# A change to a kernel

A Trainium2 kernel in raw Bass. Each change is traced through the code before it is run; then its result is given, and at the end why.

## The inputs

From the reference program:

~~~python
kernel_name = 'mk_early_fusion_d1_tok_img256_r4_0eaefa'
~~~

The reference program's inputs, by name, type and shape:

~~~text
x: float32 [16, 3, 224, 224]
txt: float32 [16, 32, 64]
L0_tok_W_embed: float32 [192, 64]
L0_tok_b_embed: float32 [64]
L0_tok_W_gcn: float32 [3, 64, 64]
L0_tok_b_gcn: float32 [3, 64]
L0_tok_W_out: float32 [64, 64]
L0_tok_b_out: float32 [64]
L0_tok_edge_index: int32 [2, 3024]
L0_attn_Wqkv: float32 [64, 192]
L0_attn_Wout: float32 [64, 64]
L0_attn_bout: float32 [64]
L0_attn_gamma: float32 [64]
L0_attn_beta: float32 [64]
L0_ffn_gate_w: float32 [64, 16]
L0_ffn_gate_b: float32 [16]
L0_ffn_w1: float32 [16, 64, 128]
L0_ffn_b1: float32 [16, 128]
L0_ffn_w2: float32 [16, 128, 64]
L0_ffn_b2: float32 [16, 64]
L0_ffn_gamma: float32 [64]
L0_ffn_beta: float32 [64]
~~~

## The kernel

This version passes the check below. Parts that the changes do not touch are left out, as marked.

~~~python
from contextlib import ExitStack
import math
import numpy as np
import concourse.bass as bass
from concourse import mybir
from concourse.alu_op_type import AluOpType as ALU
ACT = mybir.ActivationFunctionType
AX = mybir.AxisListType
F32 = mybir.dt.float32
F16 = mybir.dt.float16
BF16 = mybir.dt.bfloat16
I32 = mybir.dt.int32
GRID, PATCH, CH = 28, 8, 3
NODES = GRID * GRID
D = 64
TXT = 32
SEQ = NODES + TXT
IMAGES = 16
PAIRS = IMAGES // 2
HEADS, DH = 8, 8
TB = 112
NB = NODES // TB
TOK = SEQ // HEADS
NC = SEQ // TOK
LASTIMG = NODES - (NC - 1) * TOK
HALF = NODES // 2
RUN = PATCH // 2
KE = 2 * 2 * CH * PATCH
LAYERS = 3
EXPERTS, FF = 16, 128
GROUP = 4 * TOK
TMPS = 3
STEPS = 4 * EXPERTS
UNITS = STEPS // 2
PER = UNITS // 4
RING = 4
QUARTERS = UNITS // 2
TURNS = tuple(t for u in range(UNITS)
              for t in ((("unit", u), ("fold", (u // PER - 1) % 4)) if u % PER == 1 else (("unit", u),)))
REACH = GRID
EPS = 1e-5
SCALE = float(D) ** -0.5
TINY = 2.0 ** -60
HUGE = 3.0e38
def window(t):
    return max(0, TB * t - REACH), min(NODES, TB * (t + 1) + REACH)
GRAPH = (
# ... lines 48 to 53 left out
PIXELS = tuple(("pixels", "act", k, 40 + 3 * k) for k in range(2 * RUN))
ATTENTION = (
# ... lines 56 to 83 left out
WEIGHTS = (
# ... lines 85 to 89 left out
def build(nc, x, txt, W_embed, b_embed, W_gcn, b_gcn, W_out, b_out, edges, Wqkv, Wout, bout, ga, ba,
          gate_w, gate_b, w1, b1, w2, b2, gf, bf, c_ident, c_iota, c_mask, c_pos, gates_d, out):
    E = edges.shape[1]
    EP = 126
    EC = E // EP
    assert EP * EC == E
    with ExitStack() as ctx:
        def sb(name, shape, dt=F32):
            return ctx.enter_context(nc.sbuf_tensor(name, shape, dt))
        def sem(name):
            return ctx.enter_context(nc.semaphore(name))
        F = ctx.enter_context(nc.psum_tensor("front", [128, 4, 512], F32))
        T = ctx.enter_context(nc.psum_tensor("expert_ps", [128, 4, 512], F32))
        Z, O = T[:, 0:2], T[:, 2:4]
# ... lines 104 to 113 left out
        wk = sb("wk", [128, 128])
        wq = sb("wq", [128, 128])
        wv = sb("wv", [128, 128])
        wvT = sb("wvT", [128, 128])
        watt = sb("watt", [128, 128])
        wmean = sb("wmean", [128, 3])
        bg_rows = sb("bg_rows", [LAYERS, 2, D])
        bg = sb("bg", [128, LAYERS])
        btok = sb("btok", [TOK, D])
        batt = sb("batt", [TOK, D])
        ga_b = sb("ga_b", [TOK, D])
        ba_b = sb("ba_b", [TOK, D])
        gf_b = sb("gf_b", [TOK, D])
        bf_b = sb("bf_b", [TOK, D])
        gateb = sb("gateb", [TOK, EXPERTS])
        rev = sb("rev", [TOK, EXPERTS])
        mhalf = sb("mhalf", [128, 2 * NC])
        gw = sb("gw", [128, EXPERTS])
        gwr = sb("gwr", [128, 2, EXPERTS])
        gw3 = sb("gw3", [128, 3, EXPERTS], BF16)
        w1max = sb("w1max", [FF, EXPERTS])
        w1pow = sb("w1pow", [FF, EXPERTS])
        w1inv = sb("w1inv", [FF, EXPERTS])
        b1n = sb("b1n", [EXPERTS, FF])
        b1s = sb("b1s", [FF, EXPERTS])
        w2s = sb("w2s", [FF, EXPERTS, D])
        b2n = sb("b2n", [PER, 2 * D])
        b2p = sb("b2p", [128, PER])
        fold2 = sb("fold2", [128, D])
        adj = sb("adj", [TB, NB, NODES])
        eidx = sb("eidx", [EP, 2, EC], I32)
        ef = sb("ef", [EP, 2, EC])
        shared = [[sb("shared_0", [128, EC * NODES]), 0], [sb("shared_1", [128, 10216]), 0]]
        alone = []
        def carve(area, shape, dt=F32):
            n = int(np.prod(shape[1:])) * (4 if dt == F32 else 2) // 4
            v = area[0][0:shape[0], area[1]:area[1] + n]
            area[1] += n
            if dt != F32:
                v = v.bitcast(dt)
            names = "abcde"[:len(shape) - 1]
            return v.rearrange(f"p ({' '.join(names)}) -> p {' '.join(names)}", **dict(zip(names, shape[1:])))
        def over(shape, dt=F32):
            n = int(np.prod(shape[1:])) * (4 if dt == F32 else 2) // 4
            for area in shared:
                if area[1] + n <= area[0].shape[1]:
                    return carve(area, shape, dt)
            alone.append(sb(f"alone_{len(alone)}", shape, dt))
            return alone[-1]
# ... lines 163 to 173 left out
        ones16 = sb("ones16", [EP, TB], BF16)
        ones = sb("ones", [TB, TB])
        reach = sb("reach", [EP, EC + 1])
        far_max = sb("far_max", [1, 1])
# ... lines 178 to 183 left out
        X = over([TB, NB, 2 * D])
        H = over([128, NODES])
# ... lines 186 to 195 left out
        ET = over([128, NC, TOK])
# ... lines 197 to 204 left out
        lg = over([TOK, 2 * NC, EXPERTS])
        lg2 = over([TOK, 2 * NC, EXPERTS])
        hit = over([TOK, 2, 2 * NC, EXPERTS])
        ohot = over([TOK, 2, 2 * NC, EXPERTS])
        tv = sb("tv", [TOK, 10, 2 * NC])
# ... lines 210 to 212 left out
        x2T = over([128, 2, 2, SEQ], F16)
        gate = over([TOK, 4, 2, PER, 4])
        hid = over([FF, 4, GROUP])
        gb = over([2 * D, RING, 2, GROUP])
# ... lines 217 to 245 left out
        s_cen = sem("output_weights_centred")
        s_degs = sem("degree_sums")
        s_deg = sem("degrees")
        s_diag = sem("degree_diagonals")
        s_dsrc = sem("source_roots")
        s_ddiag = sem("roots_on_diagonals")
        s_dinv_ps = sem("roots_spread")
        s_dinv = sem("target_roots")
        s_reach = sem("edge_reach")
        s_reachT = sem("edge_reach_turned")
        s_far = sem("far_edges_known")
        s_cnt = sem("edge_counts")
        s_adj = sem("adjacency")
        s_half = sem("exponent_set")
        s_b2 = sem("expert_biases_turned")
        s_fold2 = sem("fold_matrix_set")
        counts = {
            "x_in": 192, "pixels": 2 * RUN, "txt_in": 32, "embedded": 2, "mixed": 4, "nodes": 6,
            "aggregated": 6, "graph": 6, "tokens_ps": 2, "tokens": 3, "stat": 7, "centred": 2, "squared": 3,
            "variance": 3, "rstd": 3, "normed": 3, "x1_turned": 2, "x1T_ready": 2, "keys_ps": 1, "kmax": 1,
            "kexp": 1, "keys_turned": 2, "keys_ready": 2, "kx_ps": 1, "kx_ready": 1, "kq_ps": 1, "kq_ready": 2,
            "vkq_ps": 1, "vkq_ready": 1, "heads_ps": 2, "heads_a": 1, "heads_b": 1, "heads_turned": 2,
            "zT_ready": 2, "attn_ps": 2, "attn": 2, "gam": 1, "hbeta": 1, "hres": 1, "x2_parts": 2, "x2_turned": 2, "x2T_ready": 2,
            "logits_ps": 2, "top2": 16, "top2b": 1, "top2_exp": 1, "gates": 5, "gates_turned": 1, "gates_ready": 1, "gates_out": 16,
            "hidden_ps": STEPS, "hidden": STEPS, "spread_0": 128, "spread_1": 128, "spread_2": 128, "spread_3": 128,
            "outputs_ps": UNITS, "gated": UNITS, "added": UNITS - 4,
            "fold_ps": 4, "summed": 4, "f_stat": 2, "f_squared": 2, "f_variance": 2, "f_rstd": 2,
            "f_normed": 2, "f_gamma": 2, "f_beta": 1, "final": 2, "stored": 32,
        }
        sems = {k: sem("s_" + k) for k in counts}
        def after(eng, name, p, k):
            v = p * counts[name] + k
            if isinstance(v, int) and v <= 0:
                return
            eng.wait_ge(sems[name], v)
        def bc(ap, n):
            return ap.unsqueeze(2).to_broadcast([ap.shape[0], ap.shape[1], n])
        def rows(ap, g):
            return ap.unsqueeze(1).to_broadcast([ap.shape[0], g, ap.shape[1]])
        def flat(ap):
            return ap.rearrange("p c b d -> p (c b) d")
        def bank16(i):
            return F[:, i, :].bitcast(F16)
        block = ctx.enter_context(nc.Block())
        @block.sync
        def _(sp):
            def row_bc(dst, src, n):
                return sp.dma_start(dst[0:TOK, :], src.partition_broadcast(TOK))
# ... lines 294 to 296 left out
            def load_image_part(p, part):
                sh, b, c = part // 6, part // 3 % 2, part % 3
                src = x[bass.ds(2 * p + b, 1)].rearrange("o c (i h) w -> (o c) h i w", h=PATCH)
                r = PATCH * (CH * (2 * sh + b) + c)
                sp.dma_start(xt[r:r + PATCH, :, 0:GRID * PATCH - RUN * sh], src[c, :, :, RUN * sh:]
                             ).then_inc(sems["x_in"], 16)
# ... lines 303 to 331 left out
            def load_text(p):
                after(sp, "hbeta", p, 0)
                after(sp, "centred", p, 1 - 2)
                for b in range(2):
                    sp.dma_start(hL[LASTIMG:TOK, NC - 1, b, :], txt[bass.ds(2 * p + b, 1)].rearrange("o t d -> (o t) d")
                                 ).then_inc(sems["txt_in"], 16)
            def store(p, b):
                after(sp, "final", p, b + 1)
                sp.dma_start(out[bass.ds(2 * p + b, 1)].rearrange("o (c t) d -> (o t) c d", t=TOK), fin[:, b]
                             ).then_inc(sems["stored"], 16)
            def spread(p, par, k):
                if k < RING:
                    after(sp, "gated", p - 1, UNITS - 2 * RING + 2 * k + 2)
                else:
                    after(sp, "gated", p, 2 * (k - RING) + 2)
                g, u = k // 4, 2 * (k % 4)
                for e in range(2):
                    r = 64 * (g % 2) + 32 * e + 4 * u
                    src = gates_d[par, g // 2, r:r + 8].rearrange("r t -> (r t)")
                    sp.dma_start(gb[D * e:D * (e + 1), k % RING].rearrange("p u t -> p (u t)"),
                                 src.partition_broadcast(D)).then_inc(sems[f"spread_{k % RING}"], 16)
            def body(ahead, front, par, ffn, fpar, tail, last=False):
# ... lines 354 to 367 left out
                if front is not None:
                    after(sp, "gates_ready", front, 1)
                    sp.dma_start(gates_d[par].rearrange("b r t -> r b t"), gT[:]).then_inc(sems["gates_out"], 16)
                    after(sp, "gates_out", front, 16)
                    for k in range(RING):
# ... lines 373 to 381 left out
            def put(steps, step, n, p, par):
                for what, where, idx, slot in steps:
                    if where == name and slot == n:
                        step(what, idx, p, par)
# ... lines 386 to 407 left out
        NW = 2 * 7 + 8
        @block.tensor
        def _(pe):
            mm, tr = pe.matmul, pe.transpose
            def embed(p, idx):
                after(pe, "pixels", p, RUN * (idx + 1))
                if idx == 0:
                    after(pe, "tokens", p, 0)
                for t in range(4 * idx, min(4 * idx + 4, NB)):
                    for w in range(RUN):
                        m = mm(F[0:TB, idx, 128 * (t % 4):128 * (t % 4 + 1)], px[:, w, TB * t:TB * (t + 1)],
                               wemb[:, w, :], start=(w == 0), stop=(w == RUN - 1))
                m.then_inc(sems["embedded"], 1)
# ... lines 421 to 453 left out
            def count(q, t, n0, n1, inc):
                if q >= 4:
                    pe.wait_ge(s_adj, inc * (q - 3))
                bank = (Z if q % 4 < 2 else O)[0:TB, q % 2, :]
                s0, s1 = max(n0, TB * t), min(n1, TB * (t + 1))
                for j in range(EC):
                    m = mm(bank[:, 0:n1 - n0], hot[:, 0, j, TB * t:TB * (t + 1)], hot[:, 1, j, n0:n1],
                           start=(j == 0), stop=(j == EC - 1), skip_group_check=True)
                    if j == 0 and s0 < s1:
                        mm(bank[:, s0 - n0:s1 - n0], identb[:], identb[:, s0 - TB * t:s1 - TB * t],
                           start=False, stop=False, skip_group_check=True)
                m.then_inc(s_cnt, inc)
# ... lines 466 to 476 left out
            tr(F[:, 3, 320:336], b1n[:], ident[0:EXPERTS, 0:EXPERTS])
            tr(F[:, 3, 336:336 + PER], b2n[:], ident[0:PER, 0:PER]).then_inc(s_turn, 1)
            def setup_step(what, idx, p, par):
                if what == "w1_turn":
                    pe.wait_ge(s_adj, 2 * NB)
                    for e in range(EXPERTS):
                        t = tr(Z[:, e // 8, D * (e % 8):D * (e % 8 + 1)], w1n[:, e, :], ident[0:D, 0:D])
                    t.then_inc(s_w1t, 1)
                elif what == "w1_back":
                    pe.wait_ge(s_w1c, 6)
                    for e in range(EXPERTS):
                        dst = (O if idx == 0 else Z)[:, e // 8, :].bitcast(F16)
                        t = tr(dst[:, FF * (e % 8):FF * (e % 8 + 1)], w1T[:, idx, e].rearrange("f u k -> f (u k)"),
                               ident16[:])
                    t.then_inc(s_w1p, 1)
            def front_step(what, idx, p, par):
# ... lines 493 to 544 left out
                elif what == "kx":
                    after(pe, "keys_ready", p, 2)
                    for c in range(NC):
                        m = mm(F[:, 2, 0:128], x1[:, c].rearrange("p b d -> p (b d)"), Ek[:, c, :],
                               start=(c == 0), stop=(c == NC - 1))
                    m.then_inc(sems["kx_ps"], 1)
                elif what == "kq":
                    after(pe, "kx_ready", p, 1)
                    mm(F[:, 3, 0:128], kx[:], wq[:], start=True, stop=True).then_inc(sems["kq_ps"], 1)
                elif what == "vkq":
                    after(pe, "kq_ready", p, 2)
                    mm(F[:, 2, 0:128], wvT[:], kq[:], start=True, stop=True).then_inc(sems["vkq_ps"], 1)
                elif what == "heads":
                    after(pe, "vkq_ready", p, 1)
                    for t in range(NC):
                        m = mm(F[0:TOK, 2 + t // 4, 128 * (t % 4):128 * (t % 4 + 1)], x1T[:, t, :], vkq[:],
                               start=True, stop=True)
                        if t % 4 == 3:
                            m.then_inc(sems["heads_ps"], 1)
# ... lines 564 to 571 left out
                elif what == "attn_out":
# ... lines 573 to 575 left out
                    for hp in range(HEADS):
                        m = mm(F[0:TOK, 2 + hp // 4, 128 * (hp % 4):128 * (hp % 4 + 1)], zT[:, hp, :], watt[:],
                               start=True, stop=True)
                        if hp % 4 == 3:
                            m.then_inc(sems["attn_ps"], 1)
                elif what == "x2_turn":
                    after(pe, "x2_parts", p, 2)
                    for b in range(2):
                        for c in range(NC):
                            t = tr(bank16(2 + b)[:, TOK * c:TOK * (c + 1)], x2s[:, c, b].rearrange("p u d -> p (u d)"),
                                   ident16[0:TOK, 0:TOK])
                        t.then_inc(sems["x2_turned"], 1)
                elif what == "logits":
                    after(pe, "x2T_ready", p, 2)
                    if isinstance(p, int) and p == 0:
                        pe.wait_ge(s_gw, 5)
                    for b in range(2):
                        for c in range(NC):
                            m = mm(F[0:TOK, 2 + b, 48 * c:48 * (c + 1)], x2T[:, par, b, TOK * c:TOK * (c + 1)],
                                   gw3[:].rearrange("p u e -> p (u e)"), start=True, stop=True)
                        m.then_inc(sems["logits_ps"], 1)
                elif what == "gates_turn":
                    after(pe, "gates", p, 5)
                    for b in range(2):
                        t = tr(F[:, 2, TOK * b:TOK * (b + 1)],
                               gate[:, 2 * b:2 * b + 2].rearrange("p h e u c -> p (h e u c)"), ident[0:TOK, 0:TOK])
                    t.then_inc(sems["gates_turned"], 1)
            def hidden(p, par, n):
                g, e = divmod(n, EXPERTS)
                if n == 0:
                    after(pe, "x2T_ready", p, 2)
                    if isinstance(p, int) and p == 0:
                        pe.wait_ge(s_w1s, 2)
                after(pe, "hidden", p, n - 1)
                for part in range(2):
                    m = mm(Z[:, n % 2, 0:GROUP], w1s[:, part, e, :],
                           x2T[:, par, g // 2, GROUP * (g % 2):GROUP * (g % 2 + 1)],
                           start=(part == 0), stop=(part == 1))
                m.then_inc(sems["hidden_ps"], 1)
            def bank_free(p, turn):
                kind, k = TURNS[(turn - 2) % len(TURNS)]
                q = p if turn >= 2 else p - 1
                if kind == "unit":
                    after(pe, "gated", q, k + 1)
                else:
                    after(pe, "summed", q - 1 if k == 3 else q, k + 1)
            def ffn_step(p, par, n):
                if n == 0:
                    hidden(p, par, 0)
                    hidden(p, par, 1)
                if n + 2 < STEPS:
                    hidden(p, par, n + 2)
                if n % 2 == 0:
                    return
                u = n // 2
                g, ep = divmod(u, PER)
                turn = TURNS.index(("unit", u))
                bank_free(p, turn)
                after(pe, "hidden", p, n + 1)
                for c in range(4):
                    for e in range(2):
                        m = mm(O[D * e:D * (e + 1), turn % 2, TOK * c:TOK * (c + 1)], w2s[:, 2 * ep + e, :],
                               hid[:, (n - 1 + e) % 4, TOK * c:TOK * (c + 1)], start=True, stop=True)
                m.then_inc(sems["outputs_ps"], 1)
            def final_step(what, g, p, par):
                if what == "fold":
                    turn = TURNS.index(("fold", g))
                    if isinstance(p, int) and p == 0 and g == 0:
                        pe.wait_ge(s_fold2, 2)
                    after(pe, "added", p, 7 * (g + 1))
                    if not (isinstance(p, int) and p == PAIRS - 1 and g == 3):
                        bank_free(p if g < 3 else p + 1, turn)
                    for c in range(4):
                        m = mm(O[0:TOK, turn % 2, D * c:D * (c + 1)], acc[:, g % 2, TOK * c:TOK * (c + 1)], fold2[:],
                               start=True, stop=True)
                    m.then_inc(sems["fold_ps"], 1)
            run(pe, "pe", front_step, ffn_step, final_step, setup_step)
        @block.scalar
        def _(act):
# ... lines 655 to 664 left out
            def pixels(p, k):
                idx, w = divmod(k, RUN)
                if k == 0:
                    after(act, "x_in", p, 192)
                if w == 0:
                    after(act, "embedded", p, idx - 1)
                n = slice(4 * TB * idx, min(4 * TB * (idx + 1), NODES))
                act.copy(px[:, w, n], xt[:].rearrange("p i (j w) -> p w (i j)", w=PATCH)[:, w, n]
                         ).then_inc(sems["pixels"], 1)
# ... lines 674 to 679 left out
            def setup_step(what, idx, p, par):
                if what == "w1_out":
                    act.wait_ge(s_w1p, idx + 1)
                    act.copy(w1s[:, idx].rearrange("p (h e) f -> p h (e f)", h=2), (Z if idx else O)[:].bitcast(F16)
                             ).then_inc(s_w1s, 1)
            def front_step(what, idx, p, par):
# ... lines 686 to 709 left out
                             F[0:TOK, 3, :].rearrange("p (t h e) -> p t h e", t=4, e=DH)).then_inc(sems["heads_b"], 1)
                elif what == "heads_turned":
                    for h in range(2):
                        after(act, "heads_turned", p, h + 1)
                        act.copy(zT[:, 4 * h:4 * h + 4, :].rearrange("p c t -> p (c t)"), F[:, 2 + h, 0:GROUP]
                                 ).then_inc(sems["zT_ready"], 1)
                elif what == "x2_copy":
                    for b in range(2):
                        after(act, "x2_turned", p, b + 1)
                        act.copy(x2T[:, par, b, :], bank16(2 + b)[:, 0:SEQ]).then_inc(sems["x2T_ready"], 1)
                elif what == "gates_copy":
                    after(act, "gates_turned", p, 1)
                    after(act, "gates_out", p, 0)
                    act.copy(gT[:].rearrange("p b t -> p (b t)"), F[:, 2, 0:2 * TOK]).then_inc(sems["gates_ready"], 1)
                elif what == "top2_exp":
                    after(act, "top2", p, 10)
                    act.activation(tv[:, 5], tv[:, 4], ACT.Exp).then_inc(sems["top2_exp"], 1)
            def ffn_step(p, par, n):
                if isinstance(p, int) and p == 0 and n == 0:
                    act.wait_ge(s_wcopy, 4)
                after(act, "hidden_ps", p, n + 1)
                after(act, "outputs_ps", p, n // 2 - 1)
                act.activation(hid[:, n % 4, :], Z[:, n % 2, 0:GROUP], ACT.Relu,
                               bias=b1s[:, n % EXPERTS:n % EXPERTS + 1]).then_inc(sems["hidden"], 1)
            def final_step(what, b, p, par):
                if what == "f_square":
                    after(act, "summed", p, 2 * b + 2)
                    after(act, "stored", p, 0)
                    act.activation(fin[:, b], fxc[:, b], ACT.Square).then_inc(sems["f_squared"], 1)
            run(act, "act", front_step, ffn_step, final_step, setup_step)
        @block.vector
        def _(dve):
            tt, ts, cp = dve.tensor_tensor, dve.tensor_scalar, dve.tensor_copy
            dve.wait_ge(s_edge, 16)
            cp(ef[:], eidx[:]).then_inc(s_ef, 1)
            dve.wait_ge(s_const, 32)
            cp(iota16[:], iota).then_inc(s_ef, 1)
            cp(identb[:], ident[0:TB, 0:TB]).then_inc(s_ef, 1)
            cp(ident16[:], ident[:]).then_inc(s_ef, 1)
            dve.wait_ge(s_ef, 4)
            def one_hots(a, j0, j1):
                for j in range(j0, j1):
                    m = ts(hot[:, a, j, :], iota16[0:EP, :], ef[:, a, j:j + 1], None, ALU.is_equal)
                    if a == 1:
                        m.then_inc(s_dst, 1)
                return m
            one_hots(1, 0, EC)
            tt(reach[:, 0:EC], ef[:, 0, :], ef[:, 1, :], ALU.subtract).then_inc(s_reach, 1)
            dve.wait_ge(s_reach, 1)
            dve.tensor_reduce(reach[:, EC:EC + 1], reach[:, 0:EC], AX.X, ALU.max, apply_absolute_value=True
                              ).then_inc(s_reach, 1)
            one_hots(0, 0, 3)
            dve.wait_ge(s_degs, 1)
            for h, k in ((0, 4), (1, 3)):
                tt(ddiag[:, 4 * h:4 * h + k, :], O[0:TB, h, 0:TB * k].rearrange("p (t m) -> p t m", m=TB),
                   rows(ident[0:TB, 0:TB], k), ALU.mult).then_inc(s_diag, 1)
            dve.wait_ge(s_diag, 2)
            dve.tensor_reduce(degc[:], ddiag, AX.X, ALU.add).then_inc(s_diag, 1)
            dve.wait_ge(s_diag, 3)
            ts(degc[:], degc[:], 1.0, None, ALU.add).then_inc(s_deg, 1)
            one_hots(0, 3, 12)
            dve.wait_ge(s_reachT, 1)
            dve.tensor_reduce(far_max[:], F[0:1, 2, 0:EP], AX.X, ALU.max).then_inc(s_reach, 1)
            dve.wait_ge(s_reach, 3)
            ts(far[:], far_max[:], float(REACH), None, ALU.is_gt).then_inc(s_far, 1)
            dve.wait_ge(s_dsrc, 1)
            tt(ddiag, rows(ident[0:TB, 0:TB], NB), bc(dsrc[:], TB), ALU.mult).then_inc(s_ddiag, 1)
            one_hots(0, 12, EC).then_inc(s_hot, 1)
            dve.wait_ge(s_far, 1)
            far_dve = dve.value_load(far[0:1, 0:1], min_val=0, max_val=1)
            dve.wait_ge(s_dinv, 2)
            def weigh(q, t, n0, n1, inc):
                dve.wait_ge(s_cnt, inc * (q + 1))
                dve.scalar_tensor_tensor(adj[:, t, n0:n1], (Z if q % 4 < 2 else O)[0:TB, q % 2, 0:n1 - n0],
                                         dsrc[:, t:t + 1], dinv[:, n0:n1], ALU.mult, ALU.mult).then_inc(s_adj, inc)
            with dve.If(far_dve):
                for q in range(2 * NB):
                    weigh(q, q // 2, HALF * (q % 2), HALF * (q % 2 + 1), 1)
            with dve.Else():
                for t in range(NB):
                    weigh(t, t, *window(t), 2)
            dve.wait_ge(s_turn, 1)
            cp(bg[:], F[:, 3, 0:LAYERS]).then_inc(s_wcopy, 1)
            cp(wvT[:], F[:, 3, 192:320]).then_inc(s_wcopy, 1)
            cp(b1s[:], F[:, 3, 320:336]).then_inc(s_wcopy, 1)
            cp(b2p[:], F[:, 3, 336:336 + PER]).then_inc(s_b2, 1)
            def setup_step(what, idx, p, par):
                if what == "fold_matrix":
                    tt(fold2[:], ident[:, 0:D], ident[:, D:], ALU.add).then_inc(s_fold2, 1)
                    dve.wait_ge(s_fold2, 1)
                    ts(fold2[:], fold2[:], -1.0 / D, None, ALU.add).then_inc(s_fold2, 1)
                elif what == "w1_max":
                    dve.wait_ge(s_w1t, 1)
                    for h in range(2):
                        dve.tensor_reduce(w1max[:, 8 * h:8 * h + 8], Z[:, h, :].rearrange("p (e k) -> p e k", k=D),
                                          AX.X, ALU.max, apply_absolute_value=True).then_inc(s_w1c, 1)
                    dve.wait_ge(s_w1c, 2)
                    ts(w1max[:], w1max[:], TINY, None, ALU.max).then_inc(s_w1c, 1)
                    dve.wait_ge(s_w1c, 3)
                    ts(w1pow[:].bitcast(I32), w1max[:].bitcast(I32), 0x7F800000, None, ALU.bitwise_and
                       ).then_inc(s_w1c, 1)
                    dve.wait_ge(s_w1c, 4)
                    dve.reciprocal(w1inv[:], w1pow[:]).then_inc(s_inv, 1)
                elif what == "w1_scale":
                    dve.wait_ge(s_inv, 1)
                    dve.wait_ge(s_wcopy, 3)
                    tt(b1s[:], b1s[:], w1inv[:], ALU.mult).then_inc(s_wcopy, 1)
                    for h in range(2):
                        m = tt(w1sc[:, 8 * h:8 * h + 8, :], Z[:, h, :].rearrange("p (e k) -> p e k", k=D),
                               bc(w1inv[:, 8 * h:8 * h + 8], D), ALU.mult)
                    m.then_inc(s_w1c, 1)
                elif what == "w2_scale":
                    tt(w2s[:], w2s[:], bc(w1pow[:], D), ALU.mult)
                elif what == "w1_hi":
                    dve.wait_ge(s_w1c, 5)
                    for u in range(2):
                        m = cp(w1T[:, 0, :, u, :], w1sc[:])
                    m.then_inc(s_w1hi, 1)
                elif what == "w1_lo":
                    dve.wait_ge(s_w1hi, 1)
                    m = tt(w1T[:, 1, :, idx, :], w1sc[:], w1T[:, 0, :, idx, :], ALU.subtract)
                    if idx == 1:
                        m.then_inc(s_w1c, 1)
                elif what == "gate_parts":
                    cp(gw3[:, 0, :], gw[:]).then_inc(s_gw, 1)
                    dve.wait_ge(s_gw, 1)
                    tt(gwr[:, 0, :], gw[:], gw3[:, 0, :], ALU.subtract).then_inc(s_gw, 1)
                    dve.wait_ge(s_gw, 2)
                    cp(gw3[:, 1, :], gwr[:, 0, :]).then_inc(s_gw, 1)
                    dve.wait_ge(s_gw, 3)
                    tt(gwr[:, 1, :], gwr[:, 0, :], gw3[:, 1, :], ALU.subtract).then_inc(s_gw, 1)
                    dve.wait_ge(s_gw, 4)
                    cp(gw3[:, 2, :], gwr[:, 1, :]).then_inc(s_gw, 1)
                elif what == "centre":
                    dve.tensor_reduce(wmean[:, 0:2], watt[:].rearrange("p (b d) -> p b d", b=2), AX.X, ALU.add
                                      ).then_inc(s_cen, 1)
                    dve.tensor_reduce(wmean[0:TOK, 2:3], batt[:], AX.X, ALU.add).then_inc(s_cen, 1)
                    dve.wait_ge(s_cen, 2)
                    ts(wmean[:, 0:2], wmean[:, 0:2], -1.0 / D, None, ALU.mult).then_inc(s_cen, 1)
                    ts(wmean[0:TOK, 2:3], wmean[0:TOK, 2:3], -1.0 / D, None, ALU.mult).then_inc(s_cen, 1)
                    dve.wait_ge(s_cen, 4)
                    tt(watt[:].rearrange("p (b d) -> p b d", b=2), watt[:].rearrange("p (b d) -> p b d", b=2),
                       bc(wmean[:, 0:2], D), ALU.add).then_inc(s_cen, 1)
                    ts(batt[:], batt[:], wmean[0:TOK, 2:3], None, ALU.add).then_inc(s_cen, 1)
            STAT0 = (0, 1, 4)
            def ln_sum(src, stats, groups, pre):
                dve.tensor_reduce(stats[:, 0, 0:groups], src, AX.X, ALU.add).then_inc(sems[pre + "stat"], 1)
            def ln_sub(src, dst_c, stats, groups, p, n0, pre):
                after(dve, pre + "stat", p, n0 + 1)
                ts(stats[:, 1, 0:groups], stats[:, 0, 0:groups], -1.0 / D, None, ALU.mult
                   ).then_inc(sems[pre + "stat"], 1)
                after(dve, pre + "stat", p, n0 + 2)
                tt(dst_c, src, bc(stats[:, 1, 0:groups], D), ALU.add).then_inc(sems[pre + "centred"], 1)
            def ln_var(sqv, stats, groups, p, k, n0, pre):
                after(dve, pre + "squared", p, k + 1)
                dve.tensor_reduce(stats[:, 2, 0:groups], sqv, AX.X, ALU.add).then_inc(sems[pre + "stat"], 1)
                after(dve, pre + "stat", p, n0 + 3)
                ts(stats[:, 3, 0:groups], stats[:, 2, 0:groups], 1.0 / D, EPS, ALU.mult, ALU.add
                   ).then_inc(sems[pre + "variance"], 1)
            def front_step(what, idx, p, par):
                if what == "node_copy":
                    for h, (t0, t1) in enumerate(((0, 4), (4, 7))):
# ... lines 872 to 880 left out
                        else:
                            after(dve, "mixed", p, 2 * idx + h - 1)
                            after(dve, "aggregated", p, 2 * idx)
                            cp(dst, ps).then_inc(sems["nodes"], 1)
                elif what == "tokens_copy":
                    after(dve, "tokens_ps", p, 2)
# ... lines 887 to 894 left out
                    tt(hL[0:LASTIMG, 7], F[0:LASTIMG, 1, 384:512].rearrange("p (c d) -> p c d", d=D),
                       bt[0:LASTIMG, 0:2], ALU.add).then_inc(sems["tokens"], 1)
                elif what in ("ln_sum", "ln_sub"):
                    src = (flat(hL[:]), None, flat(hres[:, par]))[idx]
# ... lines 899 to 905 left out
                elif what == "ln_apply":
# ... lines 907 to 912 left out
                    dst = (flat(x1[:]), flat(yn[:]), flat(x2[:, par]))[idx]
                    tt(dst, src, bc(st[:, idx, 4], D), ALU.mult).then_inc(sems["normed"], 1)
                elif what == "keys_max":
                    after(dve, "keys_ps", p, 1)
                    dve.tensor_reduce(kneg[:], F[:, 2:4, 0:GROUP], AX.XY, ALU.max, negate=True
                                      ).then_inc(sems["kmax"], 1)
                elif what == "keys_copy":
                    for h in range(2):
                        after(dve, "keys_turned", p, h + 1)
                        cp(Ek[:, 4 * h:4 * h + 4, :].rearrange("p c f -> p (c f)"), F[0:TOK, 2 + h, :]
                           ).then_inc(sems["keys_ready"], 1)
                elif what == "kx_copy":
                    after(dve, "kx_ps", p, 1)
                    cp(kx[:], F[:, 2, 0:128]).then_inc(sems["kx_ready"], 1)
                elif what == "kq_mask":
                    dve.reciprocal(kinv[:], ksum[:]).then_inc(sems["kq_ready"], 1)
                    after(dve, "kq_ready", p, 1)
                    after(dve, "kq_ps", p, 1)
                    dve.scalar_tensor_tensor(kq[:], F[:, 3, 0:128], kinv[:], mask[:], ALU.mult, ALU.mult
                                             ).then_inc(sems["kq_ready"], 1)
                elif what == "vkq_copy":
                    after(dve, "vkq_ps", p, 1)
                    cp(vkq[:], F[:, 2, 0:128]).then_inc(sems["vkq_ready"], 1)
                elif what == "heads_copy":
                    after(dve, "heads_ps", p, 1)
                    cp(zh[:, :, 0:4, :].rearrange("p h t e -> p t h e"),
                       F[0:TOK, 2, :].rearrange("p (t h e) -> p t h e", t=4, e=DH)).then_inc(sems["heads_a"], 1)
                elif what == "attn_bias":
                    if isinstance(p, int) and p == 0:
                        dve.wait_ge(s_cen, 6)
                    for b in range(2):
                        after(dve, "attn_ps", p, b + 1)
                        tt(xc[:].rearrange("p (c b) d -> p c b d", b=2)[:, :, b, :], F[0:TOK, 2 + b, :].rearrange("p (c d) -> p c d", d=D), rows(batt[:], NC),
                           ALU.add).then_inc(sems["attn"], 1)
                elif what == "res_gamma":
                    after(dve, "attn", p, 2)
                    tt(flat(yn[:]), xc[:], rows(ga_b[:], 2 * NC), ALU.mult).then_inc(sems["gam"], 1)
                elif what == "res_beta":
                    after(dve, "normed", p, 2)
                    after(dve, "hbeta", p, 1)
                    after(dve, "final", p - 2, 2)
                    tt(flat(hres[:, par]), flat(yn[:]), flat(hb[:]), ALU.add).then_inc(sems["hres"], 1)
                elif what == "x2_hi":
                    after(dve, "normed", p, 3)
                    cp(x2s[:, :, :, 0, :], x2[:, par]).then_inc(sems["x2_parts"], 1)
                elif what == "x2_lo":
                    v = x2[:, par]
                    after(dve, "x2_parts", p, 1)
                    tt(x2s[:, :, :, 1, :], v, x2s[:, :, :, 0, :], ALU.subtract).then_inc(sems["x2_parts"], 1)
                elif what == "top2_sum":
                    for b in range(2):
                        after(dve, "logits_ps", p, b + 1)
                        dve.tensor_reduce(lg[:, NC * b:NC * (b + 1), :],
                                          F[0:TOK, 2 + b, 0:48 * NC].rearrange("p (c u e) -> p c e u", u=3, e=EXPERTS),
                                          AX.X, ALU.add).then_inc(sems["top2"], 1)
                    after(dve, "top2", p, 2)
                    tt(lg[:], lg[:], rows(gateb[:], 2 * NC), ALU.add).then_inc(sems["top2"], 1)
                elif what == "top2_a":
                    after(dve, "top2", p, 3)
                    top(lg, 0, p, 3)
                elif what == "top2_b":
                    dve.scalar_tensor_tensor(lg2[:], ohot[:, 0], -HUGE, lg[:], ALU.mult, ALU.add
                                             ).then_inc(sems["top2"], 1)
                    after(dve, "top2", p, 8)
                    dve.tensor_reduce(tv[:, 1], lg2[:], AX.X, ALU.max).then_inc(sems["top2"], 1)
                    after(dve, "top2", p, 9)
                    tt(tv[:, 4], tv[:, 1], tv[:, 0], ALU.subtract).then_inc(sems["top2"], 1)
                elif what == "top2_c":
                    tt(hit[:, 1], lg2[:], bc(tv[:, 1], EXPERTS), ALU.is_equal).then_inc(sems["top2"], 1)
                    after(dve, "top2", p, 11)
                    tt(hit[:, 1], hit[:, 1], rows(rev[:], 2 * NC), ALU.mult).then_inc(sems["top2"], 1)
                    after(dve, "top2", p, 12)
                    dve.tensor_reduce(tv[:, 3], hit[:, 1], AX.X, ALU.max).then_inc(sems["top2"], 1)
                    after(dve, "top2", p, 13)
                    tt(ohot[:, 1], hit[:, 1], bc(tv[:, 3], EXPERTS), ALU.is_equal).then_inc(sems["top2"], 1)
                elif what == "top2_d":
                    after(dve, "top2_exp", p, 1)
                    ts(tv[:, 6], tv[:, 5], 1.0, None, ALU.add).then_inc(sems["top2"], 1)
                    after(dve, "top2", p, 15)
                    dve.reciprocal(tv[:, 7], tv[:, 6]).then_inc(sems["top2"], 1)
                    after(dve, "top2", p, 16)
                    tt(tv[:, 8], tv[:, 5], tv[:, 7], ALU.mult).then_inc(sems["gates"], 1)
                    tt(hit[:, 0], ohot[:, 0], bc(tv[:, 7], EXPERTS), ALU.mult).then_inc(sems["gates"], 1)
                    after(dve, "gates", p, 2)
                    tt(hit[:, 1], ohot[:, 1], bc(tv[:, 8], EXPERTS), ALU.mult).then_inc(sems["gates"], 1)
                    after(dve, "gates", p, 3)
                    parts = hit[:].rearrange("p k (g c) (u e) -> p k g c u e", c=4, e=2)
                    for e in range(2):
                        tt(gate[:, :, e].rearrange("p g u c -> p g c u"), parts[:, 0, :, :, :, e], parts[:, 1, :, :, :, e],
                           ALU.add).then_inc(sems["gates"], 1)
            def top(src, k, p, n0):
                dve.tensor_reduce(tv[:, k], src[:], AX.X, ALU.max).then_inc(sems["top2"], 1)
                after(dve, "top2", p, n0 + 1)
                tt(hit[:, k], src[:], bc(tv[:, k], EXPERTS), ALU.is_equal).then_inc(sems["top2"], 1)
                after(dve, "top2", p, n0 + 2)
                tt(hit[:, k], hit[:, k], rows(rev[:], 2 * NC), ALU.mult).then_inc(sems["top2"], 1)
                after(dve, "top2", p, n0 + 3)
                dve.tensor_reduce(tv[:, 2 + k], hit[:, k], AX.X, ALU.max).then_inc(sems["top2b"], 1)
                after(dve, "top2b", p, 1)
                tt(ohot[:, k], hit[:, k], bc(tv[:, 2 + k], EXPERTS), ALU.is_equal).then_inc(sems["top2"], 1)
                after(dve, "top2", p, n0 + 4)
            def ffn_step(p, par, n):
                if n % 2 == 1:
                    u = n // 2
                    g, ep = divmod(u, PER)
                    turn = TURNS.index(("unit", u))
                    k = u // 2
                    after(dve, f"spread_{k % RING}", p, 32 * (k // RING + 1))
                    after(dve, "outputs_ps", p, u + 1)
                    if ep == 0:
                        after(dve, "fold_ps", p, g - 1)
                        dst = acc[:, g % 2]
                    else:
                        after(dve, "added", p, max(7 * g + ep - TMPS, 0))
                        dst = tmp[:, (7 * g + ep) % TMPS]
                    if isinstance(p, int) and p == 0 and u == 0:
                        dve.wait_ge(s_b2, 1)
                    dve.scalar_tensor_tensor(dst, O[:, turn % 2, 0:GROUP], b2p[:, ep:ep + 1], gb[:, k % RING, u % 2, :],
                                             ALU.add, ALU.mult).then_inc(sems["gated"], 1)
            def final_step(what, b, p, par):
                if what == "f_add":
# ... lines 1034 to 1038 left out
                    tt(fxc[:, g // 2, h, :], O[0:TOK, turn % 2, 0:4 * D].rearrange("p (c d) -> p c d", d=D),
                       x2[:, par, h, g // 2, :], ALU.add).then_inc(sems["summed"], 1)
                elif what == "f_var":
                    ln_var(fin[:, b], fst, NC, p, b, b - 2, "f_")
                elif what == "f_gamma":
                    after(dve, "f_squared", p, b + 1)
                    tt(fxc[:, b], fxc[:, b], rows(gf_b[:], NC), ALU.mult).then_inc(sems["f_gamma"], 1)
                elif what == "f_apply":
                    after(dve, "f_gamma", p, b + 1)
                    after(dve, "f_rstd", p, b + 1)
                    tt(fxc[:, b], fxc[:, b], bc(fst[:, 4, 0:NC], D), ALU.mult).then_inc(sems["f_normed"], 1)
                elif what == "f_residual":
                    after(dve, "f_normed", p, b + 1)
                    after(dve, "f_beta", p, 1)
                    tt(fin[:, b], fxc[:, b], hres[:, par, :, b, :], ALU.add).then_inc(sems["final"], 1)
            run(dve, "dve", front_step, ffn_step, final_step, setup_step)
        @block.gpsimd
        def _(pool):
            tt = pool.tensor_tensor
            pool.memset(ones16[:], 1.0).then_inc(s_oned, 1)
            for w in (wemb, wg, wtok, wk, wq, wv, watt):
                m = pool.memset(w[:], 0.0)
            m.then_inc(s_wz, 1)
            pool.memset(ones[:], 1.0).then_inc(s_oned, 1)
            pool.memset(mhalf[:], -0.5).then_inc(s_half, 1)
            for e in range(EXPERTS):
                m = pool.memset(rev[:, e:e + 1], float(EXPERTS - e))
            m.then_inc(s_half, 1)
            pool.wait_ge(s_half, 2)
            pool.wait_ge(s_deg, 1)
            tt(dsrc[:], degc[:], mhalf[0:TB, 0:NB], ALU.pow).then_inc(s_dsrc, 1)
            pool.wait_ge(s_w, 16 * NW)
            def front_step(what, idx, p, par):
                if what == "ln_rstd":
                    after(pool, "variance", p, idx + 1)
                    tt(st[:, idx, 4], st[:, idx, 3], mhalf[0:TOK, 0:2 * NC], ALU.pow).then_inc(sems["rstd"], 1)
                elif what == "f_beta":
                    after(pool, "centred", p, 2)
                    tt(flat(hres[:, par]), flat(hres[:, par]), rows(bf_b[:], 2 * NC), ALU.add
                       ).then_inc(sems["f_beta"], 1)
                elif what == "hbeta":
                    if idx == 0:
                        after(pool, "tokens", p, 3)
                        after(pool, "hres", p, 0)
                        tt(flat(hb[:]), flat(hL[:]), rows(ba_b[:], 2 * NC), ALU.add).then_inc(sems["hbeta"], 1)
            def ffn_step(p, par, n):
                if n % 2 == 1:
                    u = n // 2
                    g, ep = divmod(u, PER)
                    if ep:
                        after(pool, "gated", p, u + 1)
                        after(pool, "added", p, 7 * g + ep - 1)
                        tt(acc[:, g % 2], acc[:, g % 2], tmp[:, (7 * g + ep) % TMPS], ALU.add
                           ).then_inc(sems["added"], 1)
            def final_step(what, b, p, par):
                if what == "f_rstd":
                    after(pool, "f_variance", p, b + 1)
                    tt(fst[:, 4, 0:NC], fst[:, 3, 0:NC], mhalf[0:TOK, 0:NC], ALU.pow).then_inc(sems["f_rstd"], 1)
            run(pool, "pool", front_step, ffn_step, final_step)
def constants():
    pos = np.arange(NODES, dtype=np.float32)[:, None]
# ... lines 1100 to 1110 left out
_INS = ["x", "txt", "L0_tok_W_embed", "L0_tok_b_embed", "L0_tok_W_gcn", "L0_tok_b_gcn", "L0_tok_W_out",
# ... lines 1112 to 1114 left out
def kernel(**inputs):
# ... lines 1116 to 1119 left out
    for name in _INS:
        a = np.ascontiguousarray(inputs[name])
        arrays["in_" + name] = a
        args.append(nc.dram_tensor("in_" + name, a.shape, mybir.dt.from_np(a.dtype), kind="ExternalInput").ap())
    for name, a in constants().items():
        arrays["const_" + name] = a
        args.append(nc.dram_tensor("const_" + name, a.shape, mybir.dt.from_np(a.dtype), kind="ExternalInput").ap())
    out = nc.dram_tensor("out_0", (IMAGES, SEQ, D), F32, kind="ExternalOutput").ap()
    gates_d = nc.dram_tensor("gates_d", (2, 2, 128, TOK), F32, kind="Internal").ap()
# ... lines 1129 to 1132 left out
~~~

## The check

Each version is built for the chip and then run in the instruction-level simulator with its race detector on. The run must end, and the outputs must be finite and agree with the reference within bounds. A version can fail by a data race, a semaphore race, a deadlock, NaN or inf, wrong values, a read of memory that it has not written, or a refusal by the build. The simulator fills memory that was never written with NaN and refuses most reads of bytes that still belong to an earlier tile.

## Change 1, to the kernel above

~~~diff
--- before.py
+++ after.py
@@ -126,6 +126,7 @@
         gf_b = sb("gf_b", [TOK, D])
         bf_b = sb("bf_b", [TOK, D])
         gateb = sb("gateb", [TOK, EXPERTS])
+        gbias = sb("gbias", [TB, NC, EXPERTS])
         rev = sb("rev", [TOK, EXPERTS])
         mhalf = sb("mhalf", [128, 2 * NC])
         gw = sb("gw", [128, EXPERTS])
@@ -258,6 +259,7 @@
         s_adj = sem("adjacency")
         s_half = sem("exponent_set")
         s_b2 = sem("expert_biases_turned")
+        s_gbias = sem("gate_bias_row_set")
         s_fold2 = sem("fold_matrix_set")
         counts = {
             "x_in": 192, "pixels": 2 * RUN, "txt_in": 32, "embedded": 2, "mixed": 4, "nodes": 6,
@@ -266,7 +268,7 @@
             "kexp": 1, "keys_turned": 2, "keys_ready": 2, "kx_ps": 1, "kx_ready": 1, "kq_ps": 1, "kq_ready": 2,
             "vkq_ps": 1, "vkq_ready": 1, "heads_ps": 2, "heads_a": 1, "heads_b": 1, "heads_turned": 2,
             "zT_ready": 2, "attn_ps": 2, "attn": 2, "gam": 1, "hbeta": 1, "hres": 1, "x2_parts": 2, "x2_turned": 2, "x2T_ready": 2,
-            "logits_ps": 2, "top2": 16, "top2b": 1, "top2_exp": 1, "gates": 5, "gates_turned": 1, "gates_ready": 1, "gates_out": 16,
+            "logits_ps": 2, "top2": 15, "top2b": 1, "top2_exp": 1, "gates": 4, "gates_turned": 1, "gates_ready": 1, "gates_out": 16,
             "hidden_ps": STEPS, "hidden": STEPS, "spread_0": 128, "spread_1": 128, "spread_2": 128, "spread_3": 128,
             "outputs_ps": UNITS, "gated": UNITS, "added": UNITS - 4,
             "fold_ps": 4, "summed": 4, "f_stat": 2, "f_squared": 2, "f_variance": 2, "f_rstd": 2,
@@ -589,13 +591,16 @@
                     after(pe, "x2T_ready", p, 2)
                     if isinstance(p, int) and p == 0:
                         pe.wait_ge(s_gw, 5)
+                        pe.wait_ge(s_gbias, 1)
                     for b in range(2):
+                        parts = F[0:TOK, 2 + b, :].rearrange("p (c u) -> p c u", c=NC)
+                        mm(parts[:, :, 48:64], ones[:, 0:TOK], gbias[:].rearrange("p c e -> p (c e)"), start=True, stop=True)
                         for c in range(NC):
-                            m = mm(F[0:TOK, 2 + b, 48 * c:48 * (c + 1)], x2T[:, par, b, TOK * c:TOK * (c + 1)],
+                            m = mm(parts[:, c, 0:48], x2T[:, par, b, TOK * c:TOK * (c + 1)],
                                    gw3[:].rearrange("p u e -> p (u e)"), start=True, stop=True)
                         m.then_inc(sems["logits_ps"], 1)
                 elif what == "gates_turn":
-                    after(pe, "gates", p, 5)
+                    after(pe, "gates", p, 4)
                     for b in range(2):
                         t = tr(F[:, 2, TOK * b:TOK * (b + 1)],
                                gate[:, 2 * b:2 * b + 2].rearrange("p h e u c -> p (h e u c)"), ident[0:TOK, 0:TOK])
@@ -722,7 +727,7 @@
                     after(act, "gates_out", p, 0)
                     act.copy(gT[:].rearrange("p b t -> p (b t)"), F[:, 2, 0:2 * TOK]).then_inc(sems["gates_ready"], 1)
                 elif what == "top2_exp":
-                    after(act, "top2", p, 10)
+                    after(act, "top2", p, 9)
                     act.activation(tv[:, 5], tv[:, 4], ACT.Exp).then_inc(sems["top2_exp"], 1)
             def ffn_step(p, par, n):
                 if isinstance(p, int) and p == 0 and n == 0:
@@ -795,6 +800,8 @@
             cp(b2p[:], F[:, 3, 336:336 + PER]).then_inc(s_b2, 1)
             def setup_step(what, idx, p, par):
                 if what == "fold_matrix":
+                    dve.wait_ge(s_half, 3)
+                    cp(gbias[0:1, :, :], rows(gateb[0:1, :], NC)).then_inc(s_gbias, 1)
                     tt(fold2[:], ident[:, 0:D], ident[:, D:], ALU.add).then_inc(s_fold2, 1)
                     dve.wait_ge(s_fold2, 1)
                     ts(fold2[:], fold2[:], -1.0 / D, None, ALU.add).then_inc(s_fold2, 1)
@@ -963,43 +970,42 @@
                     for b in range(2):
                         after(dve, "logits_ps", p, b + 1)
                         dve.tensor_reduce(lg[:, NC * b:NC * (b + 1), :],
-                                          F[0:TOK, 2 + b, 0:48 * NC].rearrange("p (c u e) -> p c e u", u=3, e=EXPERTS),
+                                          F[0:TOK, 2 + b, :].rearrange("p (c u e) -> p c e u", u=4, e=EXPERTS),
                                           AX.X, ALU.add).then_inc(sems["top2"], 1)
+                elif what == "top2_a":
                     after(dve, "top2", p, 2)
-                    tt(lg[:], lg[:], rows(gateb[:], 2 * NC), ALU.add).then_inc(sems["top2"], 1)
-                elif what == "top2_a":
-                    after(dve, "top2", p, 3)
-                    top(lg, 0, p, 3)
+                    top(lg, 0, p, 2)
                 elif what == "top2_b":
                     dve.scalar_tensor_tensor(lg2[:], ohot[:, 0], -HUGE, lg[:], ALU.mult, ALU.add
                                              ).then_inc(sems["top2"], 1)
+                    after(dve, "top2", p, 7)
+                    dve.tensor_reduce(tv[:, 1], lg2[:], AX.X, ALU.max).then_inc(sems["top2"], 1)
                     after(dve, "top2", p, 8)
-                    dve.tensor_reduce(tv[:, 1], lg2[:], AX.X, ALU.max).then_inc(sems["top2"], 1)
-                    after(dve, "top2", p, 9)
                     tt(tv[:, 4], tv[:, 1], tv[:, 0], ALU.subtract).then_inc(sems["top2"], 1)
                 elif what == "top2_c":
                     tt(hit[:, 1], lg2[:], bc(tv[:, 1], EXPERTS), ALU.is_equal).then_inc(sems["top2"], 1)
+                    after(dve, "top2", p, 10)
+                    tt(hit[:, 1], hit[:, 1], rows(rev[:], 2 * NC), ALU.mult).then_inc(sems["top2"], 1)
                     after(dve, "top2", p, 11)
-                    tt(hit[:, 1], hit[:, 1], rows(rev[:], 2 * NC), ALU.mult).then_inc(sems["top2"], 1)
+                    dve.tensor_reduce(tv[:, 3], hit[:, 1], AX.X, ALU.max).then_inc(sems["top2"], 1)
                     after(dve, "top2", p, 12)
-                    dve.tensor_reduce(tv[:, 3], hit[:, 1], AX.X, ALU.max).then_inc(sems["top2"], 1)
-                    after(dve, "top2", p, 13)
                     tt(ohot[:, 1], hit[:, 1], bc(tv[:, 3], EXPERTS), ALU.is_equal).then_inc(sems["top2"], 1)
                 elif what == "top2_d":
                     after(dve, "top2_exp", p, 1)
                     ts(tv[:, 6], tv[:, 5], 1.0, None, ALU.add).then_inc(sems["top2"], 1)
+                    after(dve, "top2", p, 13)
+                    tt(hit[:, 1], ohot[:, 1], bc(tv[:, 5], EXPERTS), ALU.mult).then_inc(sems["gates"], 1)
+                    after(dve, "top2", p, 14)
+                    dve.reciprocal(tv[:, 7], tv[:, 6]).then_inc(sems["top2"], 1)
+                    after(dve, "gates", p, 1)
+                    tt(hit[:, 0], ohot[:, 0], hit[:, 1], ALU.add).then_inc(sems["gates"], 1)
                     after(dve, "top2", p, 15)
-                    dve.reciprocal(tv[:, 7], tv[:, 6]).then_inc(sems["top2"], 1)
-                    after(dve, "top2", p, 16)
-                    tt(tv[:, 8], tv[:, 5], tv[:, 7], ALU.mult).then_inc(sems["gates"], 1)
-                    tt(hit[:, 0], ohot[:, 0], bc(tv[:, 7], EXPERTS), ALU.mult).then_inc(sems["gates"], 1)
                     after(dve, "gates", p, 2)
-                    tt(hit[:, 1], ohot[:, 1], bc(tv[:, 8], EXPERTS), ALU.mult).then_inc(sems["gates"], 1)
-                    after(dve, "gates", p, 3)
-                    parts = hit[:].rearrange("p k (g c) (u e) -> p k g c u e", c=4, e=2)
+                    both = hit[:, 0].rearrange("p (g c) (u e) -> p g c u e", c=4, e=2)
+                    share = tv[:, 7].rearrange("p (g c) -> p g c", c=4).unsqueeze(3).to_broadcast([TOK, 4, 4, PER])
                     for e in range(2):
-                        tt(gate[:, :, e].rearrange("p g u c -> p g c u"), parts[:, 0, :, :, :, e], parts[:, 1, :, :, :, e],
-                           ALU.add).then_inc(sems["gates"], 1)
+                        tt(gate[:, :, e].rearrange("p g u c -> p g c u"), both[:, :, :, :, e], share, ALU.mult
+                           ).then_inc(sems["gates"], 1)
             def top(src, k, p, n0):
                 dve.tensor_reduce(tv[:, k], src[:], AX.X, ALU.max).then_inc(sems["top2"], 1)
                 after(dve, "top2", p, n0 + 1)
@@ -1061,10 +1067,11 @@
             m.then_inc(s_wz, 1)
             pool.memset(ones[:], 1.0).then_inc(s_oned, 1)
             pool.memset(mhalf[:], -0.5).then_inc(s_half, 1)
+            pool.memset(gbias[:], 0.0).then_inc(s_half, 1)
             for e in range(EXPERTS):
                 m = pool.memset(rev[:, e:e + 1], float(EXPERTS - e))
             m.then_inc(s_half, 1)
-            pool.wait_ge(s_half, 2)
+            pool.wait_ge(s_half, 3)
             pool.wait_ge(s_deg, 1)
             tt(dsrc[:], degc[:], mhalf[0:TB, 0:NB], ALU.pow).then_inc(s_dsrc, 1)
             pool.wait_ge(s_w, 16 * NW)
~~~

### Trace

**Step 1. Hunks.**
- `gbias = sb("gbias", [TB, NC, EXPERTS])` adds SBUF, [112, 8, 16] F32, 512 bytes per partition.
- A new semaphore `s_gbias` is created.
- `counts`: `top2` goes 16→15 and `gates` 5→4.
- PE `logits`: a wait on `s_gbias`, a bias matmul into columns 48:64 of each 64-wide block of banks F2 and F3, and the logits moved to a pitch of 64. `gates_turn` waits for 4.
- ACT `top2_exp` waits for 9.
- DVE `fold_matrix`: waits `s_half` 3, then copies `gateb` row 0 into `gbias` row 0.
- DVE top-2: the reduction takes u=4, the bias add goes, and the gate arithmetic is reordered using `hit`, `tv[:, 5]` and `tv[:, 7]`.
- Pool: a memset of `gbias` with an `s_half` increment, and its own wait goes to 3.

**Step 2. Shapes of the bias matmul.** SEQ = 816, TOK = 102, NC = 8. `F[0:TOK, 2 + b, :]` holds 512 words, so `(c u)` with c=8 gives u=64. The output `parts[:, :, 48:64]` is [102, 8, 16], 128 columns in one 2 KiB bank. The stationary `ones[:, 0:TOK]` is [112, 102] and the moving `gbias` is [112, 128]. K is 112 on both, M = 102, both F32 in SBUF. Row count, bank limit and output element count agree. The output has two free dimensions where the moving operand is flat; 8·16 = 128, in the same order. The Trainium skill's PSUM page describes strided outputs as setting bits only on the addressed columns, so the form is legal, merely slower.

**Step 3. Does a later `start=True` damage the bias columns?** For b=0, the bias writes columns 48–63, 112–127, …, 496–511. Then c=0 writes 0–47, c=3 writes 192–239, and c=7 writes 448–495. Each has `start=True, stop=True`. By the PSUM page `first_mm` clears bits and not data, and nothing accumulates here afterwards. The bias values survive. The union is 8·64 = 512 columns, exactly what `F[0:TOK, 2 + b, :]` reads. No word is unwritten.

**Step 4. Values of the bias operand.** Pool writes zeros to all 112 rows, then DVE puts `gateb` in row 0 for every c. The product is 1·bias plus 111 zeros. `ones` is wholly set by `pool.memset(ones[:], 1.0)`, on the same Pool queue ahead of the `gbias` memset. The reduction view `p (c u e) -> p c e u` reads block c at 64c, part u at 16u: the three gw3 parts, then the bias at 48. The sum takes the same terms in the same sequence as the removed `tt(lg, gateb)`.

**Step 5. Who orders zeros, row copy and matmul?** `s_half` gets one increment from `mhalf`, one from `gbias`, one from the last `rev`: 3 in all. `dve.wait_ge(s_half, 3)` therefore needs every one, including the memset of `gbias`. The copy increments `s_gbias` once, and PE waits for 1 before the first read at p=0. Later pairs only read `gbias`. Pool's wait for 3 comes after its three increments are issued, so it cannot block itself. No printed wait still uses 2.

**Step 6. Is `gateb` loaded by then?** The copy reads `gateb` earlier than the old add did. Its DMA is in the omitted lines. Before any setup step DVE has passed `dve.wait_ge(s_turn, 1)`, raised by PE after transposes of `b1n` and `b2n`. `NW` is defined beside the PE block and Pool waits `s_w` to 16·NW; whether PE does so too, and whether `gateb` counts in it, is unseen. This stays a residual risk, with no printed line showing a fault.

**Step 7. Can the `s_gbias` wait close a cycle?** PE `logits` waits for DVE's `fold_matrix`, and DVE's `top2_sum` waits for `logits_ps`. A cycle needs `fold_matrix` placed after `top2_sum` of pair 0. `WEIGHTS` is omitted. `gate_parts`, in the same setup family, must already precede logits through `s_gw` 5. `fold_matrix` is the first branch of the setup code, but its slot is not printed, so this too remains a residue.

**Step 8. Bank reuse.** Logits now reach columns 384–511 of banks 2 and 3. The last readers there are ACT `x2_copy` (408 words) and, before it, DVE `attn_bias` (512 words). `after(pe, "x2T_ready", p, 2)` covers the first. `x2_turn` already waited `x2_parts` 2, from DVE instructions behind the attention chain, whose `res_gamma` waits `attn` 2. Next, `gates_turn` writes bank 2 after `gates` 4, which lies behind both reductions. While PE writes bank 3, DVE reads only bank 2, since it waits `b + 1`.

**Step 9. Count `top2` for pair 0.** The reductions give 1, 2, and `top2_a` waits 2. With n0=2, `top` does: max →3, wait 3; hit →4, wait 4; mult →5, wait 5; `top2b`; ohot →6, wait 6. `top2_b`: lg2 →7, wait 7; max →8, wait 8; difference →9, which is ACT's number. `top2_c`: →10, wait 10; →11, wait 11; →12, wait 12; `ohot[:, 1]` →13. `top2_d`: `tv[:, 6]` →14, reciprocal →15. The total equals 15. A middle pair, p=3, starts at 45 and ends at 60; the last, p=7, starts at 105 and ends at 120.

**Step 10. Hazards in `top2_d`.** `hit[:, 1]` is rewritten after wait 13, which proves `ohot[:, 1]` finished with both the old `hit[:, 1]` and its own output. Could `tv[:, 6]` satisfy 13 instead? Both increments come from one strictly FIFO queue, so the 13th belongs to `ohot[:, 1]`. `tv[:, 5]` is ordered by `top2_exp`. The reciprocal waits 14 for `tv[:, 6]`. `hit[:, 0]` waits `gates` 1, and the final products wait `top2` 15 and `gates` 2. They add 3 and 4; the total is 4, matching PE's wait.

**Step 11. Gate shapes and values.** `hit[:, 0]` is [102, 16, 16], so `both` is [102, 4, 4, 8, 2] and the slice [102, 4, 4, 8]. `share` is `tv[:, 7]` seen as [102, 4, 4], spread to PER = 8. The output view of `gate` is p g c u, [102, 4, 4, 8]. All have three free dimensions, as the removed form had. The one-hots are disjoint because `lg2` pushes the winner down by HUGE, so the result is r for the first and exp·r for the second, as before. `tv[:, 8]` has no reader left in the printed lines.

**Step 12. Space.** 512 bytes are added. The total cannot be formed from the printed lines, and growth is small.

**Step 13. Weighing.** No printed line yields a fault. The riskiest new access is PE's read of `gbias`, closed by `pe.wait_ge(s_gbias, 1)` over `dve.wait_ge(s_half, 3)`. What remains is the unseen `gateb` load ordering (a race if absent) and the unseen slot of `fold_matrix` (a deadlock if late). The forecast is a pass.

Verdict before the run: it passes the check (chance of passing: 80 in 100).

### Result

The version passed the check.

## Why change 1 passed

A near version failed with a data race:

~~~text
RaceCondition: Single-core race (core 0)
READ(shared_0) without proper synchronization with prior op WRITE(shared_0) which is DVE instruction #157, but this READ is only synchronized with DVE instructions through #156.
Prior Instruction I-9866 : DVE TensorTensor wait:S[s_top2]>=12 out=[dt.float32@shared_0_set+14192:[[18816, 102], [1, 256]]] in=[dt.float32@shared_0_set+13680:[[18816, 102], [1, 256]], dt.float32@tv_set+48:[[160, 102], [1, 16], [0, 16]]] op=AluOpType.is_equal  update:S[s_top2]++1
[cut]
~~~

From that version to this one:

~~~diff
--- before.py
+++ after.py
@@ -994,4 +994,5 @@
                     after(dve, "top2_exp", p, 1)
                     ts(tv[:, 6], tv[:, 5], 1.0, None, ALU.add).then_inc(sems["top2"], 1)
+                    after(dve, "top2", p, 13)
                     tt(hit[:, 1], ohot[:, 1], bc(tv[:, 5], EXPERTS), ALU.mult).then_inc(sems["gates"], 1)
                     after(dve, "top2", p, 14)
~~~

The change puts `tt(hit[:, 1], ohot[:, 1], bc(tv[:, 5], EXPERTS), ALU.mult)` ahead of the reciprocal, in place of the old product by `tv[:, 8]` that came after it. In the old kernel every gate product stood behind `after(dve, "top2", p, 16)`, which covered the write of `ohot[:, 1]`. At the new position that cover is `after(dve, "top2", p, 13)`. By the recount, `ohot[:, 1]` raises `top2` from 12 to 13.

The near version lacks only that line. Its message names a DVE write of `shared_0` that waits for 12 and applies `is_equal`. Its second input is `tv` at offset 48, which is `tv[:, 3]`, so the write is `ohot[:, 1]`. The message is cut before it names the read, but only the product above reads `ohot[:, 1]` before the wait for 14, and the added line stands directly before it. Its remaining wait, `top2_exp`, covers `top2` only to 9, and DVE's own last wait is 12. Hence "only synchronized with DVE instructions through #156".

The deciding rule comes from the message: DVE program order alone is not accepted for a read after a write. The Trainium skill's VectorE page also says that a same-engine read-after-write needs a semaphore, though it found one intervening DVE op enough, and `tv[:, 6]` stands between here. Whether the near version goes wrong on a chip is not run.

The bias path holds through `dve.wait_ge(s_half, 3)` and `pe.wait_ge(s_gbias, 1)`.

The trace in hindsight. The forecast was right. Step 10 decided it: it tied wait 13 to `ohot[:, 1]` and asked whether `tv[:, 6]` could meet it. The recount of step 9 agrees: 2 after the reductions, 6 after `top`, 9 after `top2_b`, 13 after `top2_c`, 15 at the end.

Steps 6 and 7 rested on left-out lines, the load of `gateb` and the slot of `fold_matrix`. The pass settles both in the simulator: no race was reported on `gateb`, and no deadlock on `s_gbias`. It does not settle the chip.

To carry over. When a product is moved ahead of a later semaphore wait that covered all its inputs, recount which increment each input's producer makes, and check that a wait for that number stands before the new position, even on the same VectorE queue.
